# A change to a kernel

A Trainium2 kernel in raw Bass. Each change is traced through the code before it is run; then its result is given, and at the end why.

## The inputs

From the reference program:

~~~python
kernel_name = 'mk_gnn_ffn_d2_gnn_r16_4bb171'
~~~

The reference program's inputs, by name, type and shape:

~~~text
x: float32 [6250, 256]
src: int32 [100000]
dst: int32 [100000]
edge_attr_4: float32 [100000, 4]
edge_weight: float32 [100000]
L0_gnn_W1: float32 [256, 512]
L0_gnn_b1: float32 [512]
L0_gnn_W2: float32 [512, 256]
L0_gnn_b2: float32 [256]
L0_ffn_router_w: float32 [8, 256]
L0_ffn_w1: float32 [8, 256, 256]
L0_ffn_b1: float32 [8, 256]
L0_ffn_w2: float32 [8, 256, 256]
L0_ffn_b2: float32 [8, 256]
L1_gnn_mlp_w: float32 [5, 512, 256]
L1_gnn_mlp_b: float32 [5, 256]
L1_gnn_ew1: float32 [5, 1, 128]
L1_gnn_ew2: float32 [5, 3, 128]
L1_gnn_bn_g: float32 [5, 256]
L1_gnn_bn_b: float32 [5, 256]
L1_ffn_W_gat: float32 [256, 16]
L1_ffn_att_src: float32 [4, 4]
L1_ffn_att_dst: float32 [4, 4]
L1_ffn_b_gat: float32 [16]
L1_ffn_ln_gamma: float32 [16]
L1_ffn_ln_beta: float32 [16]
L1_ffn_W1: float32 [4, 256, 512]
L1_ffn_b1: float32 [4, 512]
L1_ffn_W2: float32 [4, 512, 256]
L1_ffn_b2: float32 [4, 256]
L1_ffn_edge_index: int32 [2, 65536]
~~~

## The kernel

This version passes the check below. Parts that the changes do not touch are left out, as marked.

~~~python
from contextlib import ExitStack
import concourse.bass as bass
from concourse import mybir
F32 = mybir.dt.float32
I32 = mybir.dt.int32
BF16 = mybir.dt.bfloat16
F16 = mybir.dt.float16
ALU = mybir.AluOpType
ACT = mybir.ActivationFunctionType
AX = mybir.AxisListType
ds = bass.ds
P = 128
N, D = 6250, 256
NT = -(-N // P)
NP = NT * P
FB = D // P
# ... lines 17 to 27 left out
U = 4
S = 4
SU = S * U
AHEAD = SU - U
# ... lines 32 to 34 left out
HX = HEADS * XD
# ... lines 36 to 39 left out
START = 1
# ... lines 41 to 52 left out
RA, RC, RD = 3, 6, 2
# ... lines 54 to 59 left out
NQ = LQ + HQ
# ... lines 61 to 75 left out
class Chain:
    def __init__(self, eng, sem, base=0):
        self.eng, self.sem, self.n = eng, sem, base
    def __call__(self, ins, wait=True):
# ... lines 80 to 87 left out
class Space:
    def __init__(self, nc, ctx, sems, name):
        self.nc, self.ctx, self.sems, self.name = nc, ctx, sems, name
    def sb(self, name, shape, dt=F32):
        return self.ctx.enter_context(self.nc.sbuf_tensor(f"{self.name}_{name}", shape, dt))[:]
    def ps(self, name, shape):
        return self.ctx.enter_context(self.nc.psum_tensor(f"{self.name}_{name}", shape, F32))[:]
    def sem(self, name, dma=False, pool_dma=False):
        handle = self.nc.alloc_semaphore(f"{self.name}_{name}")
        if not pool_dma:
            self.sems.append(handle)
        if not (dma or pool_dma):
            self.nc.sync.sem_inc(handle, START)
        return handle
class Sort:
    def __init__(self, sp, sh, T, nchunks, key, rec, row, cw, one, cuts=(), keys=NT, win=None):
        parts, self.one, self.keys = P, one, keys
        self.sh, self.parts, self.T, self.nchunks = sh, parts, T, nchunks
        self.cuts = [0, *cuts, T]
        self.key, self.rec, self.row, self.cw, self.counts = key, rec, row, cw, None
# ... lines 108 to 116 left out
        self.after = sp.sb("after", [keys, nchunks])
        self.sums = sp.ps("sums", [P, 512])
        self.earlier, self.all = self.sums[:, 0:keys], self.sums[:, P:P + keys]
# ... lines 120 to 126 left out
    def dve(self, nc, dve):
        sh, parts = self.sh, self.parts
# ... lines 129 to 136 left out
        before, keys = link.n, self.keys
        def counted(w, j):
            dve.wait_ge(self.link, START + before + w - 1)
            nc.vector.tensor_scalar(self.mask[j], self.by, sh.wincol[0:parts, ds(w, 1)], 0.0, ALU.is_equal, ALU.add,
                                    accum_out=self.count[:, ds(w, 1)]).then_inc(self.link, 1)
# ... lines 142 to 164 left out
        sh = self.sh
# ... lines 166 to 175 left out
        sh, parts, n_t, before = self.sh, self.parts, t1 - t0, link.n
# ... lines 177 to 216 left out
        sh, parts = self.sh, self.parts
# ... lines 218 to 222 left out
        sh = self.sh
# ... lines 224 to 231 left out
class PackedSort(Sort):
    def __init__(self, sp, sh, T, key, rec, row, one, rows, srcs, win):
        tables = rows[PAIR_ROW:PAIR_ROW + 1, :].bitcast(I32)
        super().__init__(sp, sh, T, NQ, key, rec, row, tables[:, 0:NPR], one, keys=2 * NT, win=win)
        keys = self.keys
        self.by, self.srcs = sp.sb("by", [P, T]), srcs
        self.slots, self.landed = tables[:, PAIR_SLOT:PAIR_SLOT + NPR], tables[:, PAIR_LAND:PAIR_LAND + NPR // U]
        self.freed, self.work = tables[:, PAIR_FREE:PAIR_FREE + NQ // U], tables[:, PAIR_WORK:PAIR_WORK + NPR]
        self.heavy_at, self.heavy_end = tables[:, PAIR_HEAVY:PAIR_HEAVY + HW_N], tables[:, PAIR_END:PAIR_END + NT]
        self.pair_q, self.pair_w = rows[:, PAIR_Q:PAIR_Q + NPR], rows[:, PAIR_W:PAIR_W + NPR]
        self.wide = self.cwps_all
        self.marks, self.cum, self.low = sp.sb("marks", [P, 3, keys]), sp.sb("cum", [P, keys]), sp.sb("low", [P, keys])
        self.cols, self.split = sp.sb("cols", [keys, 3]), sp.sb("split", [keys, P])
        self.ended = sp.sb("ended", [keys, NPR])
        self.begun = self.after[:, 0:NQ // U]
        self.marked = sp.sem("marked")
        self.twice, self.upto = sp.sb("twice", [P, 2 * NT]), sp.sb("upto", [P, 2 * NT + 1])
        self.within, self.most, self.cuts_n = sp.sb("within", [P, NT]), sp.sb("most", [P, 1]), sp.sb("cuts_n", [P, 1])
        self.total, self.before = sp.sb("total", [P, 1]), self.sums[:, 3 * P:3 * P + 1]
        self.at, self.over = sp.sb("at", [P, HW_N]), sp.sb("over", [P, HW_N])
        self.totalled, self.ranked = sp.sem("totalled"), sp.sem("ranked")
    def _mark(self, nc, dve, link):
        sh, row = self.sh, slice(PAIR_ROW, PAIR_ROW + 1)
# ... lines 255 to 289 left out
    def _tables(self, nc, dve, link):
        sh, keys, row = self.sh, self.keys, slice(PAIR_ROW, PAIR_ROW + 1)
# ... lines 292 to 319 left out
        for lo, hi, first in ((0, LP, 0), (LP, NPR, NT)):
            link(nc.vector.tensor_scalar(self.pair_w[:, lo:hi], self.wide[:, lo:hi], -float(first), float(NT - 1),
                                         ALU.add, ALU.min))
            link(nc.vector.tensor_copy(self.cw[:, lo:hi], self.pair_w[row, lo:hi]))
# ... lines 324 to 332 left out
        link(nc.vector.tensor_scalar(self.slots, self.work, SU - 1, None, ALU.bitwise_and))
# ... lines 334 to 338 left out
    def pe(self, nc, pe):
        pe.wait_ge(self.totalled, START + 1)
        nc.tensor.matmul(self.before, self.sh.below, self.total, start=True, stop=True).then_inc(self.ranked, 1)
        super().pe(nc, pe)
    def _tables_pe(self, nc, pe):
        sh, keys = self.sh, self.keys
# ... lines 345 to 349 left out
        for n, by in enumerate((sh.ones[0:keys, :], self.split)):
# ... lines 351 to 358 left out
class Scatter:
    def __init__(self, sp, T, row, rec, table, last_lanes=P):
        self.T, self.row, self.rec, self.table, self.last_lanes = T, row, rec, table, last_lanes
        self.written = [sp.sem(f"written{h}", pool_dma=True) for h in range(RINGS)]
# ... lines 363 to 374 left out
    def pool_done(self, pool):
        for h, written in enumerate(self.written):
            pool.wait_ge(written, sum(t // EVERY % RINGS == h for t in range(self.T)) * 16)
def windows_of(nc, engine, cw, chunk, n):
    loads = [nc.values_load_multi_w_load_instructions(
        cw[0:1, ds(chunk + k, 4)], engines=[engine], min_val=0, max_val=NT - 1,
        skip_runtime_bounds_check_because="a count of windows, which Sort limits to NT - 1")[1]
        for k in range(0, n, 4)]
    return [w for four in loads for w in four]
def numbers_of(nc, engine, table, at, n, high):
    return nc.values_load_multi_w_load_instructions(
        table[0:1, ds(at, n)], engines=[engine], min_val=0, max_val=high,
        skip_runtime_bounds_check_because="PackedSort makes it from counts of windows and chunks")[1]
class Gather:
    def __init__(self, sp, nchunks, nodes, table, width, place=True):
        self.table, self.width = table, width
        self.turns = nchunks // SU
        self.nodes = nodes
        self.rows = [sp.sb(f"rows{s}", [P, U, width]) for s in range(S)] if place else None
        self.here = [sp.sem(f"here{s}", pool_dma=True) for s in range(S)]
        self.used = sp.sem("used")
    def pool_set(self, nc, pool, i, s):
        pool.wait_ge(self.used, START + i * SU + s * U)
        hold(pool)
        self._fetch(nc, i, s)
    def _fetch(self, nc, i, s):
        for u in range(U):
            c = i * SU + s * U + u
            nc.gpsimd.indirect_dma_start(
# ... lines 404 to 409 stand in the diff
        self.hot = [sp.sb(f"hot{s}", [P, U, P]) for s in range(S)] if place else None
        self.turns = g.turns
        self.hot_ready = sp.sem("hot_ready")
        self.bank = [sp.ps(f"bank{u}", [P, 512]) for u in range(U)]
        self.added = [sp.sem(f"added{u}") for u in range(U)]
        if agge is not None:
            self.edge_added = sp.sem("edge_added")
    def dve(self, nc, dve, it0, edge_terms, more_turns=0, more=None):
# ... lines 418 to 429 stand in the diff
                more(i)
        for i in range(more_turns, turns - 1):
            turn(i, False)
        turn(turns - 1, True)
    def _matrices(self, nc, dve, it, i, s, edge_terms):
        dve.wait_ge(self.g.used, START + it * SU + s * U)
        hold(dve)
        for u in range(U):
            c = i * SU + s * U + u
            place, weight = self.edges[:, ds(c, 1), 1], self.edges[:, ds(c, 1), 2]
            ins = nc.vector.tensor_scalar(self.hot[s][:, u, :], self.sh.iota, place, weight, ALU.is_equal, ALU.mult)
        ins.then_inc(self.hot_ready, 1)
    def _sums(self, nc, dve, it, i, s, edge_terms):
        for u, w in enumerate(windows_of(nc, mybir.EngineType.DVE, self.cw, i * SU + s * U, U)):
# ... lines 444 to 462 stand in the diff
    def pool_layer(self, nc, pool, l, a, edge_terms):
        for i in range(chunks_in(l) // SU):
            if i:
                free = numbers_of(nc, mybir.EngineType.Pool, a.free, i * S - (S - 1), S, NPR)
            for s in range(S):
                if i:
                    pool.wait_ge(a.copied, (free[s] & 1023) + (START + pairs_before(l)))
                else:
                    pool.wait_ge(a.copied, START + pairs_before(l))
                hold(pool)
                self._fetch(nc, i, s)
class PairAggregate(Aggregate):
    HALVES = 2
    def __init__(self, sp, sh, g, sort_tables, agg, agge, place, weight, listed, by, flat):
        rows = sort_tables[PAIR_ROW:PAIR_ROW + 1, :].bitcast(I32)
        super().__init__(sp, sh, g, None, rows[:, 0:NPR], agg, agge, place=False, by=by)
        self.flat, self.listed = flat, listed
        self.slots, self.land = rows[:, PAIR_SLOT:PAIR_SLOT + NPR], rows[:, PAIR_LAND:PAIR_LAND + NPR // U]
        self.free = rows[:, PAIR_FREE:PAIR_FREE + NQ // U]
        self.place, self.weight = place, weight
        self.near = [sp.sb(f"near{h}", [P, U, TW]) for h in range(self.HALVES)]
        self.attr = [sp.sb(f"attr{h}", [P, U, 4]) for h in range(self.HALVES)]
        self.raw = sp.sb("raw", [P, SU, RC])
        self.raw_here = [sp.sem(f"raw_here{s}", dma=True) for s in range(S)]
        self.landed, self.copied, self.attr_made = sp.sem("landed"), sp.sem("copied"), sp.sem("attr_made")
    @staticmethod
    def turns_in(l):
# ... lines 490 to 502 stand in the diff
        dve.wait_ge(self.g.used, START + pairs_before(l) + i * SU + s * U)
        hold(dve)
        if edge_terms:
            windows = windows_of(nc, mybir.EngineType.DVE, self.cw, i * SU + s * U, U)
        for u in range(U):
            c = i * SU + s * U + u
            place, weight = self.place[:, ds(c, 1)], self.weight[:, ds(c, 1)]
            if edge_terms:
                ins = nc.vector.scalar_tensor_tensor(self.hot[s][:, u, :], self.sh.iota, place,
                                                     self.by[:, ds(windows[u] * P, P)], ALU.is_equal, ALU.mult,
                                                     accum_out=weight)
            else:
                ins = nc.vector.tensor_scalar(self.hot[s][:, u, :], self.sh.iota, place, weight, ALU.is_equal,
                                              ALU.mult)
        ins.then_inc(self.hot_ready, 1)
    def pe_set(self, nc, pe, l, i, s, edge_terms):
        near, attr = self.near[s % self.HALVES], self.attr[s % self.HALVES]
        it = pairs_before(l) // SU + i
# ... lines 521 to 532 stand in the diff
                                       start=True, stop=True)
            ins.then_inc(self.g.used, 1)
    def act(self, nc, act, l, edge_terms, zero, before_set):
        for i in range(0, self.turns_in(l)):
            it = pairs_before(l) // SU + i
            land = numbers_of(nc, mybir.EngineType.Activation, self.land, i * S, S, NQ // U)
            for s in range(S):
                before_set(i, s)
                near, attr = self.near[s % self.HALVES], self.attr[s % self.HALVES]
                slots = numbers_of(nc, mybir.EngineType.Activation, self.slots, i * SU + s * U, U, SU - 1)
                act.wait_ge(self.g.used, START + it * SU + (s * U + AHEAD - (self.HALVES - 1) * U))
                act.wait_ge(self.landed, (land[s] & 255) + (START + chunks_before(l) // U))
                for u, slot in enumerate(slots):
                    nc.scalar.copy(near[:, u, :], self.flat[:, ds(slot * TW, TW)]).then_inc(self.copied, 1)
                if edge_terms:
                    act.wait_ge(self.copied, START + it * SU + (s * U + U))
                    hold(act)
                    for u, slot in enumerate(slots):
                        nc.scalar.activation(attr[:, u, :], self.raw.rearrange("p t w -> p (t w)")[
                            :, ds(slot * RC + 2, 4)], ACT.Identity, bias=zero[:, 0:1],
                                             scale=near[:, u, D:D + 1]).then_inc(self.attr_made, 1)
    def sp(self, nc, sp, l, edge_terms):
        turns, turn0 = chunks_in(l) // SU, chunks_before(l) // SU
        def relay(i, s):
            sp.wait_ge(self.g.here[s], (turn0 + i) * (16 * U) + 16 * U)
            hold(sp)
            if edge_terms:
# ... lines 560 to 562 left out
        def give(i, s, done):
            sp.wait_ge(self.attr_made, done + START)
            hold(sp)
            sp.dma_start(self.raw[:, s * U:(s + 1) * U, :],
                         self.listed[:, ds(i * SU + s * U, U), :]).then_inc(self.raw_here[s], 16)
        if not edge_terms:
# ... lines 569 to 576 left out
        for i in range(1, turns):
            free = numbers_of(nc, mybir.EngineType.SP, self.free, i * S - (S - 1), S, NPR)
# ... lines 579 to 583 left out
class Blocks:
    RING, LEAD = 3, 32
    def __init__(self, sp, sh, rows, take, table):
        tables = rows[PAIR_ROW:PAIR_ROW + 1, :].bitcast(I32)
        self.sh, self.table = sh, table
        self.windows, self.end = tables[:, LP:NPR], tables[:, PAIR_END:PAIR_END + NT]
        self.source, self.cell = take(P, HP), take(P, HP)
        self.codes = take(P, HCODES // 2).bitcast(F16)
        self.src_hot = [take(P, P // 2).bitcast(BF16) for _ in range(self.RING)]
        self.cell_hot = [take(P, HCODES // 2).bitcast(BF16) for _ in range(self.RING)]
        self.kept = [take(P, HCODES // 2).bitcast(F16) for _ in range(2)]
        self.zero = take(P, 1)
        self.bank = sp.ps("bank", [P, 2 * HCODES])
        self.clear, self.hots, self.paired = sp.sem("clear"), sp.sem("hots"), sp.sem("paired")
        self.taken, self.ready, self.zeroed = sp.sem("taken"), sp.sem("ready"), sp.sem("zeroed")
        self.stored = [sp.sem(f"stored{j}", dma=True) for j in range(2)]
    def reached(self, pool, t):
        n = (t - GROW_D - SPREAD_D - self.LEAD) * HP // BUILD_D
        if n > 0:
            pool.wait_ge(self.paired, START + n)
    def half(self, j):
        return self.bank[:, j * HCODES:(j + 1) * HCODES]
    def dve(self, nc, dve):
        nc.vector.memset(self.zero, 0.0).then_inc(self.zeroed, 1)
        for j in range(2):
            nc.vector.memset(self.half(j), 0.0).then_inc(self.clear, 1)
# ... lines 610 to 621 left out
    def pe(self, nc, pe):
        for n in range(0, HP, 4):
            for k, w in enumerate(windows_of(nc, mybir.EngineType.PE, self.windows, n, 4)):
# ... lines 625 to 628 left out
                for b in range(0, HCODES, 512):
                    ins = nc.tensor.matmul(self.bank[:, ds((w & 1) * HCODES + b, 512)], self.src_hot[j],
# ... lines 631 to 633 left out
    def act(self, nc, act):
        act.wait_ge(self.zeroed, START + 1)
        act.wait_ge(self.ready, START + 1)
        for w in range(NT):
            if w % 4 == 0 and w + 1 < NT:
                ends = numbers_of(nc, mybir.EngineType.Activation, self.end, w, 4, HP)
# ... lines 640 to 646 left out
            nc.scalar.copy(self.kept[w % 2], self.half(w % 2)).then_inc(self.taken, 1)
            act.wait_ge(self.taken, START + w + 1)
            nc.scalar.activation(self.half(w % 2), self.zero.to_broadcast([P, HCODES]),
# ... lines 650 to 657 left out
class Dense:
# ... lines 659 to 663 left out
    SETS = (LP // SU - FIRST) * S
    def __init__(self, sp, sh, rows, table, blocks, banks):
        tables = rows[PAIR_ROW:PAIR_ROW + 1, :].bitcast(I32)
        self.sh, self.table, self.blocks, self.bank = sh, table, blocks, banks
        self.at = tables[:, PAIR_HEAVY:PAIR_HEAVY + HW_N]
        flat = sh.h.rearrange("p f n -> p (f n)")
        words, slot = HW_N * 3 * D // 2, self.SPAN * HCODES // 2
        self.thirds = flat[:, 0:words].bitcast(BF16).rearrange("p (k q d) -> p k q d", k=HW_N, q=3)
        self.slot = [flat[:, words + j * slot:words + (j + 1) * slot].bitcast(F16).rearrange(
            "p (w c) -> p w c", w=self.SPAN) for j in range(2)]
        at = words + 2 * slot - HW_N * D
        self.fresh = flat[:, at:at + HW_N * D].rearrange("p (k d) -> p k d", k=HW_N)
        self.fresh_here = sp.sem("dense_fresh_here", dma=True)
        self.here = [sp.sem(f"dense_here{j}", dma=True) for j in range(2)]
        self.cut, self.split = sp.sem("dense_cut"), sp.sem("dense_split")
        self.summed = sp.sem("dense_summed")
        self.scaled, self.joined = sp.sem("dense_scaled"), sp.sem("dense_joined")
# ... lines 681 to 687 left out
    def load_table(self, nc, act, l):
        for k0 in range(0, HW_N, 4):
            windows = numbers_of(nc, mybir.EngineType.Activation, self.at, k0, 4, NT - 1)
            for k, w in enumerate(windows):
                act.dma_start(self.fresh[:, k0 + k, :],
                              self.table[ds(w * P, P), 0:D]).then_inc(self.fresh_here, 16)
# ... lines 694 to 712 left out
    def pe(self, nc, pe, l, i, s):
# ... lines 714 to 716 left out
        for u, q in self.of_set(k):
            g, f = divmod(u, FB)
            n, bank = self.width(g), self.bank[u % len(self.bank)]
            if q == 0:
                pe.wait_ge(self.split, START + l * S)
                pe.wait_ge(self.here[g % 2], (d * len(range(g % 2, self.GROUPS, 2)) + g // 2 + 1) * 16)
                pe.wait_ge(self.joined, START + d * self.UNITS + max(0, u - len(self.bank) + 1))
# ... lines 724 to 732 left out
    def dve(self, nc, dve, l, i, s, settled):
# ... lines 734 to 747 left out
        for u in units:
            g, f = divmod(u, FB)
            n, at = self.width(g) * P, g * self.SPAN * P
            bank = self.bank[u % len(self.bank)][:, 0:n]
            dve.wait_ge(self.summed, START + d * self.UNITS + u + 1)
            nc.vector.tensor_tensor(bank, bank, self.sh.dinv_row[:, at:at + n], ALU.mult).then_inc(self.scaled, 1)
            dve.wait_ge(self.scaled, START + d * self.UNITS + u + 1)
            to = self.sh.agg[:, f, at:at + n]
            nc.vector.tensor_tensor(to, to, bank, ALU.add).then_inc(self.joined, 1)
# ... lines 757 to 759 left out
class Grow:
    HB1, HB2, PRES, SLOTS1, SLOTS2, HIDS = 4, 2, 3, 3, 4, 4
    LEAD, COST1, COST2 = 64, 5.0, 1.76
    def __init__(self, sp, sh, spare, room, x0, both, x2, first, router, mixture):
        self.sh, self.tok, self.x0, self.both, self.x2 = sh, sh.agg, x0, both, x2
# ... lines 765 to 783 left out
        self.y, self.prod = [bank[:, 0:D] for bank in banks], banks[self.SLOTS2 - 1]
# ... lines 785 to 848 left out
        sh = self.sh
# ... lines 850 to 1111 left out
class LastFfn:
    def __init__(self, sp, sh, tok, HB, w1, b1, w2, b2, share, base, out, parts, take):
        self.tok, self.HB, self.d, self.share, self.base, self.out = tok, HB, (w1, b1, w2, b2), share, base, out
        self.parts = parts
        tiles = [take(P, GT, D) for _ in range(7)] + [sp.sb("tile", [P, GT, D])]
        self.acc, self.old = tiles[0:2], [tiles[2 + 2 * n:4 + 2 * n] for n in range(len(parts))]
        self.w1, self.w2 = sp.sb("w1", [P, FB, HB * P]), sp.sb("w2", [P, HB, D])
        self.b1, self.b2 = sp.sb("b1", [P, HB]), sp.sb("b2", [P, D])
        self.hid = [sp.sb(f"hid{j}", [P, HB, GW]) for j in range(2)]
        self.pre = [sp.ps(f"pre{j}", [P, 2, 512]) for j in range(2)]
        self.y = [sp.ps(f"y{j}", [P, 512]) for j in range(4)]
        self.loaded = sp.sem("loaded", dma=True)
        self.here, self.stored = ([sp.sem(f"{n}{j}", dma=True) for j in range(2)] for n in ("here", "stored"))
        self.pre_done, self.act_done, self.y_done = sp.sem("pre_done"), sp.sem("act_done"), sp.sem("y_done")
        self.y_used, self.part_added, self.link = sp.sem("y_used"), sp.sem("part_added"), sp.sem("link")
# ... lines 1127 to 1133 left out
        rows = self.out.shape[0] - (NG - 1) * GW
# ... lines 1135 to 1158 left out
    def pe(self, nc, pe):
        HB = self.HB
# ... lines 1161 to 1220 left out
class Norm:
    def __init__(self, sp, sh, src, normed=None, both=None, tok=None, head=None, head_out=None, add=None,
                 summed=None, depth=2):
        self.sh, self.src, self.normed, self.both, self.tok = sh, src, normed, both, tok
        self.head, self.head_out, self.add, self.summed = head, head_out, add, summed
# ... lines 1226 to 1231 left out
        self.here = [sp.sem(f"here{j}", dma=True) for j in range(depth)]
# ... lines 1233 to 1242 left out
            self.prod = sp.ps("prod", [P, 512])
            self.head_done, self.head_used = sp.sem("head_done"), sp.sem("head_used")
        if add is not None:
            self.raw = sp.sb("raw", [P, FB, GW])
            self.applied = sp.sem("applied")
            self.added = [sp.sem(f"added{j}") for j in range(2)]
# ... lines 1249 to 1254 left out
    def sp(self, nc, sp):
# ... lines 1256 to 1264 left out
        def store(g, j):
            if self.summed is not None:
                sp.wait_ge(self.added[0], START + (g + 1) * 4)
                hold(sp)
                sp.wait_ge(self.added[1], START + (g + 1) * 3)
# ... lines 1270 to 1287 left out
    def dve(self, nc, dve):
        def group(g, j, i, last):
# ... lines 1290 to 1292 left out
            if self.add is not None:
                for t in range(GT):
                    dve.wait_ge(self.add_turned, START + g * GT + t + 1)
                    nc.vector.tensor_tensor(x[:, t, :], x[:, t, :], self.turn[t % 2][:, 0:D],
                                            ALU.add).then_inc(self.added[t % 2], 1)
                dve.wait_ge(self.added[0], START + (g + 1) * 4)
                dve.wait_ge(self.added[1], START + (g + 1) * 3)
# ... lines 1300 to 1328 left out
    def pe(self, nc, pe):
        if self.add is None and self.tok is None:
            return
        for g in range(0, NG):
            if self.add is not None:
                pe.wait_ge(self.applied, START + g + 1)
                for t in range(GT):
                    j = t % 2
                    pe.wait_ge(self.added[j], START + g * (4 - j) + t // 2)
# ... lines 1338 to 1379 left out
class Degree:
    COLS = 16
    STEPS = -(-E1T // COLS)
    def __init__(self, sp, sh, win, rec, out):
        self.sh, self.win, self.rec, self.place, self.out = sh, win, rec, rec[:, :, 1], out
        bf = mybir.dt.bfloat16
        self.in_win = [sp.sb(f"in_win{j}", [P, self.COLS, NT], bf) for j in range(2)]
        self.in_place = [sp.sb(f"in_place{j}", [P, self.COLS, P], bf) for j in range(2)]
        self.away_win, self.away = sp.sb("away_win", [P, self.COLS, NT], bf), sp.sb("away", [P, self.COLS, P], bf)
        self.low, self.dinv = sp.sb("low", [NT, P]), sp.sb("dinv", [NT, P])
        bank = sp.ps("bank", [P, 512])
        self.deg, self.col = bank[0:NT, 0:P], bank[:, P:P + NT]
        self.squared, self.made, self.counted = sp.sem("squared"), sp.sem("made"), sp.sem("counted")
        self.floored, self.some_done, self.root_done = sp.sem("floored"), sp.sem("some_done"), sp.sem("root_done")
        self.inverted = sp.sem("inverted")
        self.dinv_done, self.turned = sp.sem("dinv_done"), sp.sem("turned")
        self.stored = sp.sem("stored", dma=True)
# ... lines 1397 to 1399 left out
        sh = self.sh
# ... lines 1401 to 1431 left out
        for to, away in ((self.in_win[j], self.away_win), (self.in_place[j], self.away)):
# ... lines 1433 to 1443 left out
class Layers:
    TILES = NP // HW
    LAST = N - (NP // HW - 1) * HW
    RING = 2 * GT
    STORES = [(g * GT, g * GT + GT, g % 2) for g in range(NG - 1)] + [(NT - GT, NT - 3, 0), (NT - 3, NT, 2)]
    STORED = (4, 3, 1)
    def __init__(self, sp, sh, scat, edges, pairs, table, blocks, mlp_w, mlp_b, ew1, ew2, bn_g, bn_b):
        self.sh, self.scat, self.d, self.table = sh, scat, (mlp_w, mlp_b, ew1, ew2, bn_g, bn_b), table
        self.g = FromList(sp, NQ, lambda c: edges[:, c:c + 1], table, TW, place=False)
        self.agge, rows = sh.agge, pairs[0]
        place = sp.sb("place", [P, S * U * TW])
        self.a = PairAggregate(sp, sh, self.g, *pairs, by=sh.dinv_row, flat=place)
        self.g.rows = [place[:, s * U * TW:(s + 1) * U * TW].rearrange("p (u w) -> p u w", u=U) for s in range(S)]
        self.rows = place[:, 0:self.RING * TW].rearrange("p (t w) -> p t w", t=self.RING)
        hots = sp.sb("hots", [P, S * U * P])
        self.a.hot = [hots[:, s * U * P:(s + 1) * U * P].rearrange("p (u n) -> p u n", u=U) for s in range(S)]
# ... lines 1460 to 1491 left out
        for to, src in ((self.b, mlp_b), (self.bn_g, bn_g), (self.bn_b, bn_b)):
# ... lines 1493 to 1515 left out
    def act(self, nc, act):
        sh = self.sh
# ... lines 1518 to 1533 left out
        for l in range(LAYERS):
# ... lines 1535 to 1546 left out
            for b in range(U):
                act.wait_ge(self.a.added[b], START + pairs_before(l + 1) // U)
            if l:
                act.wait_ge(self.dense.joined, START + l * Dense.UNITS)
            for m in range(self.TILES):
# ... lines 1552 to 1555 left out
                nc.scalar.activation(sh.h[:, :, here], sh.agg[:, :, here], ACT.Relu).then_inc(self.relu_done, 1)
# ... lines 1557 to 1571 left out
    def pe(self, nc, pe):
        sh = self.sh
        nc.tensor.sem_inc(self.g.used, AHEAD)
# ... lines 1575 to 1612 left out
        for l in range(LAYERS):
# ... lines 1614 to 1624 left out
            if l == 0:
# ... lines 1626 to 1628 left out
                for b in range(U):
                    pe.wait_ge(self.a.added[b], START + NPR // U)
                for m in range(self.TILES):
                    edge(m)
    def dve(self, nc, dve):
        sh = self.sh
# ... lines 1635 to 1669 left out
        def after_set(l, i, s):
            def settled():
                dve.wait_ge(self.a.added[U - 1], START + pairs_before(l) // U + i * S + s + 1)
# ... lines 1673 to 1684 left out
        for l in range(LAYERS):
# ... lines 1686 to 1691 left out
            for b in range(U):
                dve.wait_ge(self.a.added[b], START + pairs_before(l + 1) // U)
# ... lines 1694 to 1720 left out
class Shares:
    def __init__(self, sp, v, E, all_first, share, tiles=None):
        self.v, self.E, self.all_first, self.share = v, E, all_first, share
        if tiles is None:
            tiles = [sp.sb(n, [P, NT, E]) for n in ("rank", "cmp", "ex")] + [sp.sb(n, [P, NT]) for n in ("most", "total")]
        self.rank, self.cmp, self.ex, self.most, self.total = tiles
        self.low_done, self.ex_done = sp.sem("gate_low"), sp.sem("gate_ex")
    def dve(self, nc, dve, link):
        E = self.E
# ... lines 1730 to 1746 left out
class Tail:
    EARLY, ALL = 2, 3
    HB = 4
# ... lines 1750 to 1759 left out
    def __init__(self, sp, sh, h16, table, edges, cw, share, d, weights, ys, room):
        self.sh, self.h16, self.table, self.edges, self.cw, self.d = sh, h16, table, edges, cw, d
# ... lines 1762 to 1768 left out
        self.rows = [sp.sb(f"rows{s}", [P, U, GAW]) for s in range(S)]
        self.att = sp.sb("att", [P, 5, HX])
        self.row = sp.sb("row", [P, NT, GAW])
        self.prod = sp.sb("prod", [P, NT, HX])
# ... lines 1773 to 1777 left out
        self.R = U * TRI
# ... lines 1779 to 1783 left out
        self.hot = [spent[:, h * V * P:(h + 1) * V * P].rearrange("p (u n) -> p u n", u=V) for h in range(2)]
# ... lines 1785 to 1798 left out
        self.bank = [sp.ps("bank", [P, 512]), self.acc[:, 0:512]]
# ... lines 1800 to 1806 left out
        self.here = [sp.sem(f"here{s}", pool_dma=True) for s in range(S)]
# ... lines 1808 to 1867 left out
    def act(self, nc, act):
        sh = self.sh
# ... lines 1870 to 1877 left out
        def lift(g, j):
# ... lines 1879 to 1882 left out
            nc.scalar.copy(self.all[:, ds(k * U, U), :], self.rows[s][:, :, 0:AW]).then_inc(self.kept, 1)
# ... lines 1884 to 1934 left out
    def pe(self, nc, pe):
        sh = self.sh
# ... lines 1937 to 1943 left out
        def chunk(g, j, u):
# ... lines 1945 to 1949 left out
            bank = self.bank[u % 2]
# ... lines 1951 to 2021 left out
        def group(g, last, windows):
            for j in range(self.STEPS):
# ... lines 2024 to 2029 left out
                after = look_up(k + 1, 1 - h) if more else None
# ... lines 2031 to 2043 left out
    def _max(self, nc, dve, c, w, red):
        dve.wait_ge(self.reduced, START + c + 2)
        dve.wait_ge(self.maxed, START + c)
        to = self.top[:, ds(w, 1), :]
        nc.vector.tensor_tensor(to, to, red, ALU.max).then_inc(self.maxed, 1)
    def dve(self, nc, dve):
        sh = self.sh
# ... lines 2051 to 2058 left out
        for n, to in ((0, self.row[:, :, 0:HEADS]), (1, self.node[:, :, 0:HEADS])):
# ... lines 2060 to 2208 left out
class AddTurned:
    def __init__(self, sp, sh, table):
        self.sh, self.table = sh, table
        self.x = [sp.sb(f"x{j}", [P, D]) for j in range(2)]
        self.turn = sp.ps("turn", [P, 512])[:, 0:D]
        self.here = [sp.sem(f"here{j}", dma=True) for j in range(2)]
        self.turned, self.added = sp.sem("turned"), sp.sem("added")
    def sp(self, nc, sp):
        def load(t, j, n):
            sp.wait_ge(self.turned, START + t - 1) if n is None else sp.wait_ge(self.turned, START)
            hold(sp)
            sp.dma_start(self.x[j], self.table[ds(t * P, P), :]).then_inc(self.here[j], 16)
# ... lines 2221 to 2226 left out
    def pe(self, nc, pe, i, j):
        t = i * 2 + j
        pe.wait_ge(self.here[j], i * 16 + 16)
        pe.wait_ge(self.added, START + t)
# ... lines 2231 to 2235 left out
    def dve(self, nc, dve, t):
        dve.wait_ge(self.turned, START + t + 1)
        hold(dve)
        to = self.sh.agg[:, :, ds(t * P, P)]
        nc.vector.tensor_tensor(to, to, self.turn.rearrange("p (f n) -> p f n", f=FB), ALU.add).then_inc(self.added, 1)
class Spread:
    FROM = LQ // P
    def __init__(self, sp, sh, take, numbers, srcs, pair_q, pair_w, place, source, cell):
        self.sh, self.numbers, self.pair_q, self.pair_w, self.place = sh, numbers, pair_q, pair_w, place
        self.srcs, self.blocks = srcs[:, self.FROM * P:NQ], (source, cell)
        n = NQ - self.FROM * P
        self.lane = take(P, 1)
        self.turned = [take(P, P) for j in range(2)]
        self.picks = [take(P, NPR) for j in range(2)]
        self.code, self.code_i, self.code_j = take(P, n), take(P, n).bitcast(I32), take(P, n).bitcast(I32)
        self.window, self.below = take(P, n), take(P, n)
        self.code_turned = [take(P, P) for j in range(2)]
        self.got, self.fits = take(P, HP), take(P, HP)
        self.got_i = take(P, HP).bitcast(I32)
        self.turn = sp.ps("turn", [P, 4, P])
        self.sums, self.code_sums = sp.ps("sums", [P, 1024]), sp.ps("code_sums", [P, 512])
        self.numbered, self.flipped = sp.sem("numbered"), sp.sem("flipped")
        self.made, self.taken, self.link, self.coded = sp.sem("made"), sp.sem("taken"), sp.sem("link"), sp.sem("coded")
        self.parts = [(k, min(P, NQ - k)) for k in range(0, NQ, P)]
        self.made_by = [0]
        for n in range(len(self.parts)):
            self.made_by.append(self.made_by[-1] + (3 if n >= self.FROM else 2))
# ... lines 2263 to 2287 left out
        sh, code, i, j = self.sh, self.code, self.code_i, self.code_j
# ... lines 2289 to 2325 left out
def program(nc, x, src, dst, edge_attr_4, edge_weight, L0_gnn_W1, L0_gnn_b1, L0_gnn_W2, L0_gnn_b2, L0_ffn_router_w,
# ... lines 2327 to 2329 left out
    table = lambda name, shape: nc.dram_tensor(name, shape, F32, kind="Internal").ap()
# ... lines 2331 to 2335 left out
    blocks = nc.dram_tensor("blocks", [NT, P, HCODES], F16, kind="Internal").ap()
    parts_y = [table(f"part_y{e}", [NP, D]) for e in range(Tail.ALL)]
    lanes = lambda lst: lst.rearrange("(p c) w -> p (c w)", p=P)
    with ExitStack() as whole:
        sb = lambda name, shape, dt=F32: whole.enter_context(nc.sbuf_tensor(name, shape, dt))[:]
        sh = Shared()
        rows = sb("rows", [P, NP])
        cwD = rows[64:65, 0:NC2].bitcast(I32)
        sh.agge = rows[0:4, :]
        sh.h, sh.agg = sb("h", [P, FB, NP]), sb("agg", [P, FB, NP])
        sh.ident, sh.iota, sh.ones = (sb(n, [P, P]) for n in ("ident", "iota", "ones"))
        sh.wincol = sb("wincol", [P, 2 * NT])
        sh.src_count, sh.first = sb("src_count", [P, NT]), sb("first", [P, 1])
        sh.scale, sh.shift, sh.dinv_col = sb("scale", [P, FB]), sb("shift", [P, FB]), sb("dinv_col", [P, NT])
# ... lines 2350 to 2362 left out
        cwA, recA = take(1, NC1).bitcast(I32), take(P, E1T, RA)
# ... lines 2364 to 2368 left out
        take = cut(sh.agg)
        src_sb, dst_sb = take(P, E1T).bitcast(I32), take(P, E1T).bitcast(I32)
        sh.chunkrow, sh.below = take(P, max(NC1, NPR)), take(P, P)
# ... lines 2372 to 2385 left out
        def setup(space):
            sp_ = space("in")
            one, one_made = sp_.ps("one", [P, 512])[:, 0:1], sp_.sem("one_made")
            sort = Sort(space("sort"), sh, E1T, NC1, src_sb, recA, rowA, cwA, one, (FIRST_A,))
# ... lines 2390 to 2396 left out
            def load(sp, to, of, done):
                whole, rest = of[0:E1W * P], of[E1W * P:E1]
                if len(of.shape) == 1:
                    sp.dma_start(to[:, 0:E1W], whole.rearrange("(p t) -> p t", p=P)).then_inc(done, 16)
                    sp.dma_start(to[0:E1R, E1W:E1T], rest.rearrange("(p t) -> p t", t=1)).then_inc(done, 16)
                else:
                    sp.dma_start(to[:, 0:E1W, :], whole.rearrange("(p t) w -> p t w", p=P)).then_inc(done, 16)
                    sp.dma_start(to[0:E1R, E1W, :], rest).then_inc(done, 16)
            with nc.Block() as block:
                @block.sync
                def _(sp):
# ... lines 2408 to 2413 left out
                    for n, to in ((0, from_sb), (1, to_sb)):
                        sp.dma_start(to, L1_ffn_edge_index[n].rearrange("(p t) -> p t",
# ... lines 2416 to 2428 left out
                def _(pool):
                    for to in (src_sb, dst_sb):
                        nc.gpsimd.memset(to[:, E1W:E1T], OUTSIDE)
# ... lines 2432 to 2448 left out
                    for n, pad in enumerate(pads):
# ... lines 2450 to 2485 left out
        def place_first(space):
            norm = Norm(space("norm"), sh, x0, normed=xn0, depth=1)
            with ExitStack() as psum:
                numbers = space("numbers")
                bank, numbers_made = numbers.ps("bank", [P, 512]), numbers.sem("made")
                one = bank[:, 0:1]
                sortC = PackedSort(space("sortC"), sh, E1T, dst_sb, recC, rowC, one, rows, src_sb, winC)
                sortD = Sort(space("sortD"), sh, E2T, NC2, to_sb, recD, rowD, cwD, one)
# ... lines 2494 to 2507 left out
                        norm.dve(nc, dve)
                        dve.wait_ge(numbers_made, START + 1)
                        sortC.dve(nc, dve)
                        sortD.dve(nc, dve)
                    @block.tensor
                    def _(pe):
                        sortC.pe(nc, pe)
                        sortD.pe(nc, pe)
        def first_sums(space):
            sp_ = space("sums")
            edges = sp_.sb("edges", [P, NC1, RA])
            g = Gather(space("gather"), NC1, lambda c: edges.bitcast(I32)[:, c, 0:1], xn0, D)
            a = Aggregate(space("agg"), sh, g, edges, cwA, sh.agg)
            add = AddTurned(space("add"), sh, xn0)
            deg = Degree(space("deg"), sh, winC, recC, dinv)
            here, zeroed = sp_.sem("here", dma=True), sp_.sem("zeroed")
            with nc.Block() as block:
                @block.sync
                def _(sp):
                    sp.dma_start(edges.rearrange("p c w -> p (c w)"), lanes(listA)).then_inc(here, 16)
                    add.sp(nc, sp)
                    deg.sp(nc, sp)
                @block.scalar
                def _(act):
                    deg.act(nc, act)
# ... lines 2533 to 2535 left out
                    hold(pool)
                    for i in range(0, g.turns):
                        for s in range(S):
                            g.pool_set(nc, pool, i, s)
                @block.vector
                def _(dve):
                    nc.vector.memset(sh.agg, 0.0).then_inc(zeroed, 1)
                    dve.wait_ge(zeroed, START + 1)
                    dve.wait_ge(here, 16)
                    hold(dve)
                    def add_own(t):
                        dve.wait_ge(a.added[U - 1], START + (t + 1) * S)
                        add.dve(nc, dve, t)
                        dve.wait_ge(add.added, START + t + 1)
                    a.dve(nc, dve, 0, False, NT, add_own)
                    deg.dve_end(nc, dve)
                @block.tensor
                def _(pe):
                    nc.tensor.sem_inc(g.used, AHEAD)
                    def turn(i):
                        for s in range(S):
                            a.pe_set(nc, pe, i, s)
                    for i in range(0, NT // 2):
# ... lines 2559 to 2570 left out
        def dense(space, ffn, pool_part=None, ones=None):
# ... lines 2572 to 2594 left out
        def grow_rows(space):
            row = lambda a: a.rearrange("(o m) -> o m", o=1)
            grow = Grow(space("grow"), sh, cut(sh.h, spare_from), rows[:, PAIR_W + NPR:], x0, both1, x2,
# ... lines 2598 to 2619 left out
            sh.h, sh.agg = sh.agg, sh.h
        def messages(space):
            sp_ = space("msg")
            edges = sp_.sb("edges", [P, NQ], I32)
            place, weight = sp_.sb("place", [P, NPR]), sp_.sb("weight", [P, NPR])
            sh.dinv_row = sp_.sb("dinv_row", [P, NP])
            here = sp_.sem("here", dma=True)
            with ExitStack() as part:
                space2 = lambda n: Space(nc, part, sp_.sems, "msg_" + n)
                take = cut(sh.agg)
# ... lines 2630 to 2633 left out
                with nc.Block() as block:
# ... lines 2635 to 2639 left out
                    def _(act):
                        act.wait_ge(listed_here, 16)
                        hold(act)
                        nc.scalar.copy(edges, listed.bitcast(I32)[:, :, 0])
# ... lines 2644 to 2657 left out
            with ExitStack() as part:
                build = Blocks(Space(nc, part, sp_.sems, "msg_blocks"), sh, rows, cut(sh.agg, NQ * RC), blocks)
# ... lines 2660 to 2675 left out
            layers = Layers(space("layers"), sh, scatD, edges, (rows, sh.agg, sh.agge, place, weight,
# ... lines 2677 to 2694 left out
        def last_mixture(space):
            sp_ = space("gat")
            share = sp_.sb("share", [P, NT, XD])
            with ExitStack() as part:
                space2 = lambda n: Space(nc, part, sp_.sems, "gat_" + n)
                q = space2("in")
                h16, edges = q.sb("h16", [P, NT, HX]), q.sb("edges", [P, NC2, RD])
# ... lines 2702 to 2704 left out
                here, edges_here, listed = q.sem("here", dma=True), q.sem("edges_here", dma=True), q.sem("listed")
# ... lines 2706 to 2788 left out
~~~

## The check

Each version is built for the chip and then run in the instruction-level simulator with its race detector on. The run must end, and the outputs must be finite and agree with the reference within bounds. A version can fail by a data race, a semaphore race, a deadlock, NaN or inf, wrong values, a read of memory that it has not written, or a refusal by the build. The simulator fills memory that was never written with NaN and refuses most reads of bytes that still belong to an earlier tile.

## Change 1, to the kernel above

~~~diff
--- before.py
+++ after.py
@@ -404,6 +404,7 @@
                 out=self.rows[s][:, u, :], out_offset=None, in_=self.table,
                 in_offset=bass.IndirectOffsetOnAxis(ap=self.nodes(c), axis=0)).then_inc(self.here[s], 16)
 class Aggregate:
+    LEAD = 2
     def __init__(self, sp, sh, g, edges, cw, agg, agge=None, place=True, by=None):
         self.by = by
         self.sh, self.g, self.edges, self.cw, self.agg, self.agge = sh, g, edges, cw, agg, agge
@@ -418,12 +419,13 @@
         turns = self.turns
         def turn(i, last):
             for s in range(S):
-                if s + 1 < S:
-                    self._matrices(nc, dve, it0 + i, i, s + 1, edge_terms)
+                if s + self.LEAD < S:
+                    self._matrices(nc, dve, it0 + i, i, s + self.LEAD, edge_terms)
                 elif not last:
-                    self._matrices(nc, dve, it0 + i + 1, i + 1, 0, edge_terms)
+                    self._matrices(nc, dve, it0 + i + 1, i + 1, s + self.LEAD - S, edge_terms)
                 self._sums(nc, dve, it0 + i, i, s, edge_terms)
-        self._matrices(nc, dve, it0, 0, 0, edge_terms)
+        for s in range(self.LEAD):
+            self._matrices(nc, dve, it0, 0, s, edge_terms)
         if more_turns:
             for i in range(0, more_turns):
                 turn(i, False)
@@ -444,19 +446,25 @@
             dve.wait_ge(self.g.used, START + it * SU + (s * U + u + 1 + AHEAD))
             dve.wait_ge(self.added[(u - 1) % U], START + it * S + s + (u > 0))
             to = self.agg[:, :, ds(w * P, P)]
-            prod = self.bank[u][:, 0:D].rearrange("p (f n) -> p f n", f=FB)
+            prod = self.product(it * S + s, u, edge_terms).rearrange("p (f n) -> p f n", f=FB)
             nc.vector.tensor_tensor(to, to, prod, ALU.add).then_inc(self.added[u], 1)
             if edge_terms:
                 dve.wait_ge(self.edge_added, START + it * SU + (s * U + u + U))
                 te = self.agge[:, ds(w * P, P)]
                 nc.vector.tensor_tensor(te, te, self.bank[u][0:4, D:D + P], ALU.add).then_inc(self.edge_added, 1)
+    def product(self, n, u, edge_terms):
+        half = 0 if edge_terms else n % 2
+        return self.bank[u][:, half * D:(half + 1) * D]
     def pe_set(self, nc, pe, it, s):
-        pe.wait_ge(self.hot_ready, START + it * S + (s + 1))
+        n = it * S + s
+        pe.wait_ge(self.hot_ready, START + n + 1)
         pe.wait_ge(self.g.here[s], it * (16 * U) + 16 * U)
         for u in range(U):
-            pe.wait_ge(self.added[u], START + it * S + s)
+            if n > 1:
+                pe.wait_ge(self.added[u], START + n - 1)
+            to = self.product(n, u, False)
             for f in range(FB):
-                ins = nc.tensor.matmul(self.bank[u][:, f * P:(f + 1) * P], self.g.rows[s][:, u, f * P:(f + 1) * P],
+                ins = nc.tensor.matmul(to[:, f * P:(f + 1) * P], self.g.rows[s][:, u, f * P:(f + 1) * P],
                                        self.hot[s][:, u, :], start=True, stop=True)
             ins.then_inc(self.g.used, 1)
 class FromList(Gather):
@@ -490,13 +498,14 @@
         return pairs_in(l) // SU
     def dve(self, nc, dve, l, edge_terms, after_set):
         turns = self.turns_in(l)
-        self._matrices(nc, dve, l, 0, 0, edge_terms)
+        for s in range(self.LEAD):
+            self._matrices(nc, dve, l, 0, s, edge_terms)
         for i in range(turns):
             for s in range(S):
-                if s + 1 < S:
-                    self._matrices(nc, dve, l, i, s + 1, edge_terms)
+                if s + self.LEAD < S:
+                    self._matrices(nc, dve, l, i, s + self.LEAD, edge_terms)
                 elif i + 1 < turns:
-                    self._matrices(nc, dve, l, i + 1, 0, edge_terms)
+                    self._matrices(nc, dve, l, i + 1, s + self.LEAD - S, edge_terms)
                 self._sums(nc, dve, pairs_before(l) // SU + i, i, s, edge_terms)
                 after_set(i, s)
     def _matrices(self, nc, dve, l, i, s, edge_terms):
@@ -521,12 +530,13 @@
         pe.wait_ge(self.hot_ready, START + it * S + (s + 1))
         for u in range(U):
             pe.wait_ge(self.copied, START + it * SU + (s * U + u + 1))
-            pe.wait_ge(self.added[u], START + it * S + s)
+            pe.wait_ge(self.added[u], START + it * S + s - (0 if edge_terms else 1))
+            to = self.product(it * S + s, u, edge_terms)
             if edge_terms:
                 pe.wait_ge(self.attr_made, START + it * SU + (s * U + u + 1))
                 pe.wait_ge(self.edge_added, START + it * SU + (s * U + u + 1))
             for f in range(FB):
-                ins = nc.tensor.matmul(self.bank[u][:, f * P:(f + 1) * P], near[:, u, f * P:(f + 1) * P],
+                ins = nc.tensor.matmul(to[:, f * P:(f + 1) * P], near[:, u, f * P:(f + 1) * P],
                                        self.hot[s][:, u, :], start=True, stop=True)
             if edge_terms:
                 ins = nc.tensor.matmul(self.bank[u][0:4, D:D + P], attr[:, u, :], self.hot[s][:, u, :],
~~~

### Trace

1. The diff, hunk by hunk.
- Hunk 1: `Aggregate.LEAD = 2`, inherited by `PairAggregate`.
- Hunk 2: `Aggregate.dve` builds `hot` two sets ahead instead of one.
- Hunk 3: `_sums` reads through `product`, which picks columns 0:256 or 256:512 of `self.bank[u]`. `pe_set` writes there, and its wait on `added[u]` drops from START+n to START+n-1, or to none for n = 0 and 1.
- Hunk 4: `PairAggregate.dve` gets the same lead of two.
- Hunk 5: `PairAggregate.pe_set` waits one lower on `added[u]` when there are no edge terms, and writes through `product`.

2. Is `hot[s]` overwritten too early with the larger lead? `_matrices` waits `self.g.used, START + it * SU + s * U`. PE adds AHEAD = 12 at the start and then 1 per chunk. For the set whose first chunk is c, the wait means c-12 chunks are done. The last user of the same `hot[s]` is the set at c-16..c-13, which is c-12 chunks in all. For sets 0, 1 and 2 the wait is START, START+4 and START+8, met by the initial 12. The bound is exact and belongs to the set, not to the lead.

3. Do the loop indices cover every set once? The prologue builds 0 and 1. In a turn, s=0 builds 2, s=1 builds 3, s=2 builds (i+1, 0) and s=3 builds (i+1, 1). On the last turn, s=0 and 1 still build 2 and 3, and s=2 and 3 build nothing. `hot_ready` therefore rises once per set in order, as PE's START+n+1 expects. `PairAggregate.dve` follows the same pattern with `i + 1 < turns`.

4. Can the lead deadlock? Before summing set k, DVE builds k+2, which needs PE finished with set k-2. PE's set k-2 needs `hot_ready` k-1, already given, and sums up to k-4 (up to k-3 with edge terms), which precede in DVE order. `near` is freed by `START + it * SU + (s * U + AHEAD - (self.HALVES - 1) * U)`, which is chunk c-4 done and does not depend on the sums. `add_own(t)` waits for set 4t+3, whose matrices were built in the same turn. No cycle appears in the printed lines; the PE interleaving at 2559 on is left out.

5. Are the product operands legal? Each bank is `sp.ps(f"bank{u}", [P, 512])`, which is 512 x 4 = 2048 bytes, one PSUM bank. Half 1 is columns 256:512, and the two 128-column matmuls fill it inside that bank. The DVE add takes one PSUM input, `prod`, and SBUF `to`. No space is added.

6. Do the start flags hurt the other half? Every matmul has `start=True, stop=True`. The Trainium skill's PSUM page states that the first-matmul flag clears written bits over the whole bank but leaves the data. Nothing accumulates over several matmuls, so the finished half keeps its values.

7. Are the same bytes safe without edge terms? PE's set n waits for n-1 adds on bank u, sets 0..n-2. Set n-2 was the previous user of half n%2. Sets 0 and 1 meet unused halves. On the DVE side, `START + it * SU + (s * U + u + 1 + AHEAD)` waits for the chunk's last matmul. By address the reuse is ordered.

8. What happens where an edge layer precedes a plain one? Its last set n-1 used half 0, and set n (even) also uses half 0 while waiting only for n-1 adds. PE additionally needs `hot_ready` for set n. DVE issues that set after layer l's final `dve.wait_ge(self.a.added[b], START + pairs_before(l + 1) // U)`, so the product bytes are ordered. Half 1 of set n+1 also overlaps the old edge columns D:D+P. Their last reads precede these matrices in DVE's strict FIFO, and `hot_ready` follows them. Any further wait on `edge_added` at the boundary is in left-out lines, so this place yields no finding.

9. Are the two halves separate as far as PSUM is concerned? They share one bank and all four quadrants. The PSUM page says to guard by bank × quadrant, not by address: a TensorE write and a VectorE read of disjoint columns of one bank raise a collision on hardware. What orders DVE's read of set n-1 in bank u against PE's write of set n in bank u?
- Take n=1, u=0 in `first_sums`. PE waits `hot_ready` START+2 and `here[1]`, with no wait on `added[0]`, because `if n > 1` is false. It writes `bank[0][:, 256:512]`.
- DVE's sum for set 0, u=0 waits `used` START+13, set when PE finished chunk 0. It then reads `bank[0][:, 0:256]`.
- Chunk 4 on PE needs only matrices of set 1, built before that sum, and its gathered rows. Neither waits for the sum. In turn, the sum waits for chunk 0 and not for chunk 4. The two accesses are unordered both ways.

10. Does some later pair of lines close it? Middle trip, n=20, u=2: PE waits `added[2]` at START+19, meaning sets 0..18 are added. Set 19's read of bank 2 may be running while PE writes the other half. `hot_ready` START+21 comes from matrices built before the sums of set 18, so it does not include the sum of set 19 either. Under the old lead of one, matrices 20 came before the sums of 19 as well, and only START+n on `added` kept the bank exclusive. That wait is the one lowered.

11. Does the pair path differ? With no edge terms PE waits START+n-1 and for `copied`. `copied` depends on `used` and `landed`, not on `added`. The same unordered pair recurs in the plain layers. With edge terms the old wait and half 0 remain, so layers with edge terms stay as before.

12. Weighing. Indices, `hot` reuse, progress and bytes all hold. The fault is the shared bank: PE's write of one half against DVE's read of the other, with nothing ordering them, first possible in `first_sums` at set 1 and repeated over many sets. A detector working by bank would report it; one working by bytes alone, or a schedule that never overlaps, would let it pass with correct values. The expected first failure is a PSUM bank conflict, with a remaining chance of a clean run.

Verdict before the run: it fails with a data race (chance of passing: 27 in 100).

### Result

The version failed with a data race.

~~~text
PsumBankConflict: PSUM bank conflict (core 0): DVE READ(p3_agg_bank0) and the earlier PE WRITE(p3_agg_bank0) both use PSUM bank 0, partitions 0-31, and nothing orders them: the earlier instruction is PE instruction #31 and engine DVE is only synchronized with PE instructions through #23.
Prior Instruction I-21611 :  PE Matmult out=[dt.float32@p3_agg_bank0_set+384:[[512, 128], [1, 128]]] in=[dt.float32@p3_agg_hot1_set:[[512, 128], [1, 128]], dt.float32@p3_gather_rows1_set+128:[[1024, 128], [1, 128]]] start_tensor_calc=True stop_tensor_calc=True tile_size=(128, 128) tile_position=(0, 0)  update:S[p3_gather_used]++1
Current Instruction I-10760 : DVE TensorTensor out=[dt.float32@agg_set:R[DVE_tmp_10765][[12544, 128], [6272, 2], [1, 128]]] in=[dt.float32@agg_set:R[DVE_tmp_10765][[12544, 128], [6272, 2], [1, 128]], dt.float32@p3_agg_bank0_set:[[512, 128], [1, 256]]] op=AluOpType.add  update:S[p3_agg_added0]++1
~~~

## Trying a fix

Step 9 found this: PE #31 writes `bank0` from column 384 with `hot1`; DVE, synchronized only through #23, reads columns 0:256. Repair here keeps both halves of a bank in one phase; pairing neighbouring chunks retains the extra set in flight. Step 11's pair path needs it too.

~~~diff
--- before.py
+++ after.py
@@ -444,5 +444,5 @@
     def _sums(self, nc, dve, it, i, s, edge_terms):
         for u, w in enumerate(windows_of(nc, mybir.EngineType.DVE, self.cw, i * SU + s * U, U)):
-            dve.wait_ge(self.g.used, START + it * SU + (s * U + u + 1 + AHEAD))
+            dve.wait_ge(self.g.used, START + it * SU + (s * U + (u if edge_terms else u | 1) + 1 + AHEAD))
             dve.wait_ge(self.added[(u - 1) % U], START + it * S + s + (u > 0))
             to = self.agg[:, :, ds(w * P, P)]
@@ -454,6 +454,6 @@
                 nc.vector.tensor_tensor(te, te, self.bank[u][0:4, D:D + P], ALU.add).then_inc(self.edge_added, 1)
     def product(self, n, u, edge_terms):
-        half = 0 if edge_terms else n % 2
-        return self.bank[u][:, half * D:(half + 1) * D]
+        bank, half = (u, 0) if edge_terms else (n % 2 * (U // 2) + u // 2, u % 2)
+        return self.bank[bank][:, half * D:(half + 1) * D]
     def pe_set(self, nc, pe, it, s):
         n = it * S + s
@@ -462,5 +462,5 @@
         for u in range(U):
             if n > 1:
-                pe.wait_ge(self.added[u], START + n - 1)
+                pe.wait_ge(self.added[u | 1], START + n - 1)
             to = self.product(n, u, False)
             for f in range(FB):
@@ -531,5 +531,5 @@
         for u in range(U):
             pe.wait_ge(self.copied, START + it * SU + (s * U + u + 1))
-            pe.wait_ge(self.added[u], START + it * S + s - (0 if edge_terms else 1))
+            pe.wait_ge(self.added[u if edge_terms else u | 1], START + it * S + s - (0 if edge_terms else 1))
             to = self.product(it * S + s, u, edge_terms)
             if edge_terms:
~~~

Even and odd sets now use different bank pairs. DVE reads only after both chunks of a bank are written, and PE rewrites it only after the odd chunk's add, which follows the even one. Neither wait needs a later sum, so no cycle appears, and no PSUM is added. The remaining risk is the step from edge to plain layers, likely covered by `hot_ready`, and left-out users of these banks; a pass is the likelier outcome. Chance of passing: 83 in 100.

The patched version passed the check.

The run confirms the pairing: without edge terms DVE sums after both chunks of a bank are written, and PE rewrites after the odd chunk's add. It was not run on a chip. "Even and odd sets now use different bank pairs" fails with edge terms, where every set still uses all four banks. Given up is overlap within a pair. The pair-path hunk was not tested alone; `hot_ready` at the layer boundary was a guess about left-out lines.

## Why change 1 failed

The deciding rule is that two engines must be ordered per bank × quadrant, disjoint columns included; the Trainium skill's PSUM page states it. Before the change, `START + it * S + s` on `added[u]` let PE write a bank only after its previous sum. A run on a chip would go wrong if the accesses overlap: that page reports an error status and wrong data for a TensorE write against a VectorE read.

The trace in hindsight. The verdict was right. Step 9 decided it, and its START+13 holds when recounted, as does sets 0..18 for n=20 in step 10. Two steps are inexact: the wait on `near` in step 4 means that c-4 chunks are done, the last of them chunk c-5, and "stay as before" in step 11 holds for the banks and their waits only, since the lead of two reaches the layers with edge terms too. Step 12's doubt about a detector working "by bytes alone" is settled: this one works by bank and partitions, and the ground that it reports is missing order, not overlap in time.

Step 8 relies on the order of calls in `Layers`, which is left out. Step 11 passes over `before_set(i, s)` in `act`, whose body is left out, so the pair path's conflict was likely but was not shown by a run. The patched version keeps the lead of two and the lowered counts, which supports steps 2 to 4 in the simulator.

To carry over. When a change splits one PSUM bank into two column halves for double buffering and lowers the reuse wait, check that one engine's access to one half, such as PE's write, is still ordered with another engine's access to the other, such as VectorE's read, because the rule goes by bank × quadrant and not by column.
